# Ordering of background weight and activation preparation against the prefetch of prepared blocks in a two-level Winograd conditional-dense kernel

A Trainium2 kernel in Tile, reviewed for correctness before it was run.

## The reference

~~~python
import numpy as np
import jax
import jax.numpy as jnp
def _softmax(x, axis=-1):
    return jax.nn.softmax(x, axis=axis)
def _gelu(x):
    return jax.nn.gelu(x, approximate=True)
def _silu(x):
    return jax.nn.silu(x)
def _sigmoid(x):
    return jax.nn.sigmoid(x)
def _layernorm(x, axis=-1, eps=1e-05):
    m = jnp.mean(x, axis=axis, keepdims=True)
    v = jnp.var(x, axis=axis, keepdims=True)
    return (x - m) / jnp.sqrt(v + eps)
def _scatter_add(tgt, idx, src, axis=0):
    return tgt.at[idx].add(src)
def _segment_sum(src, seg, n):
    return jax.ops.segment_sum(src, seg, n)
kernel_name = 'mk_cond_resid_d2_seqx_r2_223f79'
def setup_inputs(seed: int=0):
    np.random.seed(seed)
    _w = jnp.asarray
    def _rec_inputs():
        import jax
        import jax.numpy as jnp
        _rk = jax.random.key(seed)
        x = -0.0003929 + 0.9999 * jax.random.normal(jax.random.fold_in(_rk, 1), (2, 2048, 512), jnp.float32)
        _lenS = 2048 - jax.random.randint(jax.random.fold_in(_rk, 7), (2,), 0, max(1, 2048 // 4) + 1, jnp.int32)
        _lenS2 = 2048 - jax.random.randint(jax.random.fold_in(_rk, 8), (2,), 0, max(1, 2048 // 4) + 1, jnp.int32)
        itok_B_0_2 = jax.random.randint(jax.random.fold_in(_rk, 11), (2,), 0, 3, jnp.int32)
        itok_B_0_63 = jax.random.randint(jax.random.fold_in(_rk, 12), (2,), 0, 64, jnp.int32)
        return (x, itok_B_0_2, itok_B_0_63)
    x, itok_B_0_2, itok_B_0_63 = _rec_inputs()
    def _L0_cond_setup():
        import jax, jax.numpy as jnp
        import numpy as np
        B, S, D, F, E = (8, 1024, 512, 2048, 5)
        def _dense(x, wi_, wo_):
            return jax.nn.relu(x @ wi_) @ wo_
        key = jax.random.key(seed)
        ks = jax.random.split(key, 9)
        sc = 0.02
        return {'hidden_states': jax.random.normal(ks[0], (B, S, D), jnp.float32), 'type_label': jax.random.randint(ks[1], (B,), 0, E, jnp.int32), 'wi': jax.random.normal(ks[2], (E, D, F), jnp.float32) * sc, 'wo': jax.random.normal(ks[3], (E, F, D), jnp.float32) * sc, 'swi': jax.random.normal(ks[4], (2, D, F), jnp.float32) * sc, 'swo': jax.random.normal(ks[5], (2, F, D), jnp.float32) * sc, 'g1': jax.random.normal(ks[6], (3 * D, D), jnp.float32) * sc, 'g2': jax.random.normal(ks[7], (D, 3), jnp.float32) * sc}
    _L0_cond_all = _L0_cond_setup()
    _L0_cond_in = {k: v for k, v in _L0_cond_all.items() if k in ('wi', 'wo', 'swi', 'swo', 'g1', 'g2')}
    del _L0_cond_all
    def _L1_cond_setup():
        import jax, jax.numpy as jnp
        import numpy as np
        NUM_CATEGORIES = 64
        INPUT_DIM = 512
        HIDDEN_DIM = 512
        B = 128
        S = 64
        key = jax.random.key(seed)
        kx, kc, kw = jax.random.split(key, 3)
        x = jax.random.normal(kx, (B, S, INPUT_DIM), dtype=jnp.float32)
        cat_ids = jax.random.randint(kc, (B,), 0, NUM_CATEGORIES, dtype=jnp.int32)
        W = 0.02 * jax.random.normal(kw, (NUM_CATEGORIES, INPUT_DIM, HIDDEN_DIM), dtype=jnp.float32)
        b = jnp.zeros((NUM_CATEGORIES, HIDDEN_DIM), dtype=jnp.float32)
        return {'x': x, 'cat_ids': cat_ids, 'W': W, 'b': b}
    _L1_cond_all = _L1_cond_setup()
    _L1_cond_in = {k: v for k, v in _L1_cond_all.items() if k in ('W', 'b')}
    del _L1_cond_all
    return {'x': x, 'itok_B_0_2': itok_B_0_2, 'itok_B_0_63': itok_B_0_63, 'L0_cond_wi': _L0_cond_in['wi'], 'L0_cond_wo': _L0_cond_in['wo'], 'L0_cond_swi': _L0_cond_in['swi'], 'L0_cond_swo': _L0_cond_in['swo'], 'L0_cond_g1': _L0_cond_in['g1'], 'L0_cond_g2': _L0_cond_in['g2'], 'L1_cond_W': _L1_cond_in['W'], 'L1_cond_b': _L1_cond_in['b']}
def reference(x, itok_B_0_2, itok_B_0_63, L0_cond_wi, L0_cond_wo, L0_cond_swi, L0_cond_swo, L0_cond_g1, L0_cond_g2, L1_cond_W, L1_cond_b):
    import jax
    import jax.numpy as jnp
    def _L0_cond_ref(hidden_states, type_label, wi, wo, swi, swo, g1, g2):
        import jax, jax.numpy as jnp
        import numpy as np
        B, S, D, F, E = (8, 1024, 512, 2048, 5)
        def _dense(x, wi_, wo_):
            return jax.nn.relu(x @ wi_) @ wo_
        x = hidden_states
        s0 = _dense(x, swi[0], swo[0])
        s1 = _dense(x, swi[1], swo[1])
        wi_sel = wi[type_label]
        wo_sel = wo[type_label]
        h = jax.nn.relu(jnp.einsum('bsd,bdf->bsf', x, wi_sel))
        eo = jnp.einsum('bsf,bfd->bsd', h, wo_sel)
        gate_in = jnp.concatenate([eo[:, 0], s0[:, 0], s1[:, 0]], axis=-1)
        w = jax.nn.softmax(jax.nn.relu(gate_in @ g1) @ g2, axis=-1)
        w = w[:, :, None, None]
        return eo * w[:, 0] + s0 * w[:, 1] + s1 * w[:, 2]
    def _L1_cond_ref(x, cat_ids, W, b):
        import jax, jax.numpy as jnp
        import numpy as np
        NUM_CATEGORIES = 64
        INPUT_DIM = 512
        HIDDEN_DIM = 512
        B = 128
        S = 64
        selected_W = W[cat_ids]
        selected_b = b[cat_ids]
        out = jnp.einsum('bsd,bdh->bsh', x, selected_W) + selected_b[:, None, :]
        return out
    x = x + _L0_cond_ref(x, itok_B_0_2, L0_cond_wi, L0_cond_wo, L0_cond_swi, L0_cond_swo, L0_cond_g1, L0_cond_g2)
    x = x + _L1_cond_ref(x, itok_B_0_63, L1_cond_W, L1_cond_b)
    return x
_drawn_inputs = setup_inputs
def setup_inputs(seed=0):
    import zlib
    import numpy as np
    out = dict(_drawn_inputs(seed))
    spreads = {'L1_cond_b': (0.0, 0.1)}
    factors = {'L0_cond_g1': 8.0, 'L0_cond_g2': 8.0}
    for name, (base, spread) in spreads.items():
        noise = np.random.default_rng([zlib.crc32(name.encode()), seed]).standard_normal(out[name].shape)
        drawn = base * np.exp(spread * noise) if base else spread * noise
        out[name] = jnp.asarray(drawn.astype(out[name].dtype))
    for name, factor in factors.items():
        out[name] = (out[name] * factor).astype(out[name].dtype)
    return out
~~~

## The kernel before

This version produced NaN or inf:

~~~text
NonfiniteError: ws_0_1_1_145 has 16384 nan elements, 25%
~~~

~~~python
from contextlib import ExitStack
import concourse.bass as bass
import concourse.tile as tile
from concourse import mybir
from concourse.masks import make_identity
from concourse._compat import with_exitstack
F32 = mybir.dt.float32
AF = mybir.ActivationFunctionType
ALU = mybir.AluOpType
AX = mybir.AxisListType
PSUM = bass.MemoryType.PSUM
DRAM = bass.MemoryType.DRAM
P = 128
TB = 1024
TQ = 256
NP = 7
ADD, SUB = ALU.add, ALU.subtract
SLOT_A = {1: 0, 2: 2, 4: 3, 3: 4, 5: 5, 6: 6, 7: 7}
SLOT_B = {1: 0, 2: 2, 3: 3, 4: 4, 5: 5, 6: 6, 7: 7}
@with_exitstack
def cond_resid_kernel(
    ctx: ExitStack,
    tc: tile.TileContext,
    x: bass.AP,
    type_label: bass.AP,
    cat_ids: bass.AP,
    wi: bass.AP,
    wo: bass.AP,
    swi: bass.AP,
    swo: bass.AP,
    g1: bass.AP,
    g2: bass.AP,
    W: bass.AP,
    bvec: bass.AP,
    out: bass.AP,
):
    nc = tc.nc
    B, S, D = x.shape
    E, _, F = wi.shape
    NCAT = W.shape[0]
    NX = g2.shape[1]
    DC = D // P
    NG = F // P // 4
    NBB = S // TB
    NB = B * NBB
    assert DC == 4 and NG == 4
    const = ctx.enter_context(tc.tile_pool(name="const", bufs=1))
    qp = ctx.enter_context(tc.tile_pool(name="q", bufs=4))
    xop = ctx.enter_context(tc.tile_pool(name="xo", bufs=2))
    wp = ctx.enter_context(tc.tile_pool(name="w", bufs=12))
    snp = ctx.enter_context(tc.tile_pool(name="sn", bufs=8))
    topp = ctx.enter_context(tc.tile_pool(name="top", bufs=6))
    yp = ctx.enter_context(tc.tile_pool(name="y", bufs=1))
    bigp = ctx.enter_context(tc.tile_pool(name="big", bufs=4))
    iop = ctx.enter_context(tc.tile_pool(name="io", bufs=2))
    small = ctx.enter_context(tc.tile_pool(name="small", bufs=1))
    ps = ctx.enter_context(tc.tile_pool(name="ps", bufs=2, space=PSUM))
    dram = ctx.enter_context(tc.tile_pool(name="dram", bufs=1, space=DRAM))
    ids = const.tile([1, 2, B], type_label.dtype, name="ids")
    nc.sync.dma_start(out=ids[:, 0, :], in_=type_label.rearrange("(o b) -> o b", o=1))
    nc.sync.dma_start(out=ids[:, 1, :], in_=cat_ids.rearrange("(o b) -> o b", o=1))
    label = [
        nc.sync.value_load(ids[0:1, 0, b : b + 1], min_val=0, max_val=E - 1)
        for b in range(B)
    ]
    cat = [
        nc.sync.value_load(ids[0:1, 1, b : b + 1], min_val=0, max_val=NCAT - 1)
        for b in range(B)
    ]
    ident = const.tile([P, P], F32, name="ident")
    make_identity(nc, ident)
    ones = const.tile([P, P], F32, name="ones")
    nc.vector.memset(ones, 1.0)
    g2_sb = const.tile([P, DC, NX], F32, name="g2_sb")
    nc.sync.dma_start(out=g2_sb, in_=g2.rearrange("(c p) n -> p c n", p=P))
    wi_v = wi.rearrange("e (c p) (r f) -> p (e c) r f", p=P, r=4)
    swi_v = swi.rearrange("e (c p) (r f) -> p (e c) r f", p=P, r=4)
    wo_v = wo.rearrange("e (r g p) d -> p (e r) g d", p=P, g=NG)
    swo_v = swo.rearrange("e (r g p) d -> p (e r) g d", p=P, g=NG)
    W_v = W.rearrange("e (c p) d -> p (e c) d", p=P)
    g1_v = g1.rearrange("(k p) d -> p k d", p=P)
    NE = 2 + B
    units = [(e, blk) for e in range(2) for blk in range(NB)]
    units += [(2 + b, b * NBB + t) for b in range(B) for t in range(NBB)]
    ws = {
        (e, kind, i): dram.tile([P, 8, 512], F32, name=f"ws_{e}_{kind}_{i}")
        for e in range(NE)
        for kind in range(2)
        for i in range(1, 8)
    }
    xs = {
        (blk, i): dram.tile([P, 8, TQ], F32, name=f"xs_{blk}_{i}")
        for blk in range(NB)
        for i in range(1, 8)
    }
    xr = {blk: dram.tile([P, 16, TQ], F32, name=f"xr_{blk}") for blk in range(NB)}
    ys = {
        (j, blk): dram.tile([P, DC, TB], F32, name=f"ys_{j}_{blk}")
        for j in range(NX)
        for blk in range(NB)
    }
    def blocks4(t, off=0):
        return t[:, off : off + 2048].rearrange(
            "p (a b c d f) -> p a b c d f", a=2, b=2, c=2, d=2
        )
    def small_bufs(tag):
        return [(bigp.tile([P, 2048], F32, tag="big", name=f"{tag}_{n}"), 0) for n in range(4)]
    def large_bufs(tag):
        a = qp.tile([P, 4096], F32, tag="q", name=f"{tag}_qa")
        b = qp.tile([P, 4096], F32, tag="q", name=f"{tag}_qb")
        return [(a, 0), (a, 2048), (b, 0), (b, 2048)]
    def sums(eng, kind, pick, put):
        s = {}
        for n in (3, 4, 5, 6, 7):
            s[n] = put(n)
        if kind == "a":
            a11, a12, a21, a22 = pick(0, 0), pick(1, 0), pick(0, 1), pick(1, 1)
            todo = [
                (s[5], a21, a22, ADD),
                (s[7], a11, a21, SUB),
                (s[6], s[5], a11, SUB),
                (s[3], a12, s[6], SUB),
            ]
        else:
            b11, b12, b21, b22 = pick(0, 0), pick(0, 1), pick(1, 0), pick(1, 1)
            todo = [
                (s[5], b12, b11, SUB),
                (s[7], b22, b12, SUB),
                (s[6], b22, s[5], SUB),
                (s[4], b21, s[6], SUB),
            ]
        for o, i0, i1, op in todo:
            yield lambda o=o, i0=i0, i1=i1, op=op: eng.tensor_tensor(o, i0, i1, op)
    def prep(eng, kind, bufs, load, store, dst, lo, lag):
        slot = SLOT_A if kind == "a" else SLOT_B
        n0 = 3 if kind == "a" else 4
        place = lambda n: slot[n] - 4
        (tr, orw), (tsm, os_), (to, oo), (tq, oq) = bufs()
        raw = blocks4(tr, orw)
        sm = tsm[:, os_ : os_ + 2048].rearrange("p (s b d f) -> p s b d f", s=4, b=2, d=2)
        o_raw = to[:, oo : oo + 2048].rearrange("p (a c s f) -> p a c s f", a=2, c=2, s=4)
        o_sum = tq[:, oq : oq + 2048].rearrange("p (n s f) -> p n s f", n=4, s=4)
        yield from load(raw, tr, orw)
        for f in sums(
            eng,
            kind,
            lambda r, c: raw[:, r, :, c, :, :],
            lambda n: sm[:, place(n), :, :, :] if 4 <= slot.get(n, 0) else None,
        ):
            f()
            yield
        for f in sums(
            eng,
            kind,
            lambda r, c: raw[:, :, r, :, c, :],
            lambda n: o_raw[:, :, :, place(n), :] if 4 <= slot.get(n, 0) else None,
        ):
            f()
            yield
        for f in sums(
            eng,
            kind,
            lambda r, c: sm[:, :, r, c, :],
            lambda n: o_sum[:, :, place(n), :] if 4 <= slot.get(n, 0) else None,
        ):
            f()
            yield
        for _ in range(lag):
            yield
        for i in range(1, 8):
            d = dst(i)
            q = slot[i]
            if q < 4:
                a, c = divmod(q, 2)
                for b in range(2):
                    store(d[:, 2 * b : 2 * b + 2, lo : lo + P], raw[:, a, b, c, :, :])
                store(d[:, 4:8, lo : lo + P], o_raw[:, a, c, :, :])
            else:
                store(
                    d[:, 0:4, lo : lo + P],
                    sm[:, q - 4, :, :, :].rearrange("p b d f -> p (b d) f"),
                )
                store(d[:, 4:8, lo : lo + P], o_sum[:, q - 4, :, :])
            yield
    def store_act(o, i):
        nc.scalar.dma_start(out=o, in_=i)
    def prep_w(e, kind, g, eng, bufs=small_bufs, lag=2):
        cols = slice(g * P, (g + 1) * P)
        def load(raw, t, off):
            if kind == 0:
                for c in range(DC):
                    if e < 2:
                        src = swi_v[:, e * DC + c, :, cols]
                    else:
                        src = wi_v[:, bass.ds(label[e - 2] * DC + c, 1), :, cols]
                        src = src.rearrange("p o r f -> p (o r) f")
                    nc.sync.dma_start(
                        out=t[:, off + c * 512 : off + (c + 1) * 512].rearrange(
                            "p (r f) -> p r f", r=4
                        ),
                        in_=src,
                    )
            else:
                if e < 2:
                    src = swo_v[:, e * 4 : e * 4 + 4, g, :]
                else:
                    src = wo_v[:, bass.ds(label[e - 2] * 4, 4), g, :]
                nc.sync.dma_start(
                    out=t[:, off : off + 2048].rearrange("p (r d) -> p r d", r=4), in_=src
                )
            for _ in range(lag):
                yield
        yield from prep(
            eng,
            "a",
            lambda: bufs(f"pw_{e}_{kind}_{g}"),
            load,
            store_act,
            lambda i: ws[e, kind, i],
            g * P,
            lag,
        )
    def prep_x(blk, h, eng, bufs=small_bufs, lag=2):
        b, t0 = divmod(blk, NBB)
        def load(raw, t, off):
            xn, pt = {}, {}
            def fetch(q):
                r0 = t0 * TB + q * TQ + h * P
                xn[q] = iop.tile([P, D], F32, tag="xn", name=f"xn_{blk}_{h}_{q}")
                nc.sync.dma_start(out=xn[q], in_=x[b, r0 : r0 + P, :])
            fetch(0)
            fetch(1)
            for _ in range(lag):
                yield
            dst = t[:, off : off + 2048].rearrange("p (c q f) -> p c q f", c=4, q=4)
            for q in range(4):
                pt = ps.tile([P, DC, P], F32, tag="m", name=f"pt_{blk}_{h}_{q}")
                for c in range(DC):
                    nc.tensor.transpose(pt[:, c, :], xn[q][:, c * P : (c + 1) * P], ident)
                nc.scalar.activation(dst[:, :, q, :], pt, AF.Copy)
                if q + 2 < 4:
                    fetch(q + 2)
                yield
            store_act(
                xr[blk][:, :, h * P : (h + 1) * P],
                t[:, off : off + 2048].rearrange("p (n f) -> p n f", f=P),
            )
        yield from prep(
            eng,
            "b",
            lambda: bufs(f"px_{blk}_{h}"),
            load,
            store_act,
            lambda i: xs[blk, i],
            h * P,
            lag,
        )
    SEQ_UP = [
        ("x", 1, 0), ("x", 1, 1), ("z", 2, 0), ("x", 6, 0), ("x", 6, 1), ("z", 2, 1),
        ("x", 7, 0), ("x", 7, 1), ("y", 5, 0), ("y", 5, 1), ("x", 4, 0), ("x", 4, 1),
        ("y", 3, 0), ("y", 3, 1),
    ]
    K_UP = [1, 2, 6, 7, 5, 4, 3]
    I_UP = [1, 6, 2, 5, 7, 4, 3]
    SEQ_DN = ["z2", "x6", "y5", "x7", "x1", "x4", "y3"]
    K_DN = [1, 2, 6, 5, 7, 4, 3]
    I_DN = [1, 2, 3, 7, 6, 5, 4]
    SNAP = {1: "a", 6: "b", 7: "c"}
    w_order = []
    for n, (e, blk) in enumerate(units):
        w_order += [(n, 0, i, k) for i in I_UP for k in K_UP]
        dn = [(n, 1, i, k) for i in I_DN for k in K_DN]
        for j in range(1, 7):
            at = dn.index((n, 1, I_DN[j], 1))
            dn.insert(at - 2, dn.pop(at))
        w_order += dn
    w_tiles, w_next = {}, [0]
    def fetch_w(upto):
        while w_next[0] < min(upto, len(w_order)):
            n, kind, i, k = w_order[w_next[0]]
            e = units[n][0]
            t = wp.tile([P, NG, P], F32, tag="w", name=f"w_{n}_{kind}_{i}_{k}")
            nc.sync.dma_start(
                out=t.rearrange("p g f -> p (g f)"), in_=ws[e, kind, i][:, SLOT_A[k], :]
            )
            w_tiles[n, kind, i, k] = t
            w_next[0] += 1
    w_used = [0]
    def used_w():
        w_used[0] += 1
        fetch_w(w_used[0] + 11)
    x_tiles = {}
    def fetch_x(n, i):
        blk = units[n][1]
        t = xop.tile([P, 8, TQ], F32, tag="xo", name=f"xo_{n}_{i}")
        nc.sync.dma_start(out=t, in_=xs[blk, i])
        x_tiles[n, i] = t
    bg = []
    def step(k=1):
        for _ in range(k):
            while bg:
                try:
                    next(bg[0][1])
                    break
                except StopIteration:
                    bg.pop(0)
    def finish(names):
        while any(name in names for name, _ in bg):
            step()
    def qtile(n, name):
        t = qp.tile([P, 4096], F32, tag="q", name=f"{name}_{n}")
        return t
    def blk_of(t, r, q):
        o = (r * 2 + q) * 1024
        return t[:, o : o + 1024].rearrange("p (g t) -> p g t", g=NG)
    INNER = {11: (0, 0), 12: (0, 1), 21: (1, 0), 22: (1, 1)}
    def up(n):
        O = {}
        plan = {
            1: ("store", 11, None),
            6: ("acc", 21, 11),
            2: ("acc", 11, 11),
            5: ("store", 22, None),
            7: ("acc", 21, 21),
            4: ("acc", 21, 21),
            3: ("acc", 12, 12),
        }
        def half(q, cc, d):
            return blk_of(O[q], *INNER[cc])[:, 2 * d : 2 * d + 2, :]
        def relu(q):
            for cc in (11, 21, 22, 12):
                v = blk_of(O[q], *INNER[cc])
                nc.scalar.activation(v, v, AF.Relu)
        for j, i in enumerate(I_UP):
            mode, dst, src = plan[i]
            if dst not in O:
                O[dst] = qtile(n, f"h{dst}")
            bank, sn = {}, {}
            def take(cc, d, p, s=None):
                if s is None:
                    if mode == "store":
                        nc.scalar.activation(half(dst, cc, d), p, AF.Copy)
                    else:
                        nc.vector.tensor_tensor(half(dst, cc, d), p, half(src, cc, d), ADD)
                elif mode == "store":
                    nc.vector.tensor_tensor(half(dst, cc, d), p, s, ADD)
                else:
                    nc.vector.tensor_tensor(s, p, s, ADD)
                    nc.gpsimd.tensor_tensor(half(dst, cc, d), half(src, cc, d), s, ADD)
            if j == 0 and n == 0:
                fetch_x(n, i)
            nxt = (n, I_UP[j + 1]) if j + 1 < NP else None
            last_use = {}
            for s, (_, k, _) in enumerate(SEQ_UP):
                last_use[k] = s
            for s, (bk, k, d) in enumerate(SEQ_UP):
                first = (bk, k) in (("x", 1), ("y", 5), ("z", 2))
                if first:
                    bank[bk, d] = ps.tile(
                        [P, 2, TQ], F32, tag=bk, name=f"u{bk}_{n}_{i}_{d}"
                    )
                p = bank[bk, d]
                wt = w_tiles[n, 0, i, k]
                for g in range(2):
                    nc.tensor.matmul(
                        p[:, g, :],
                        lhsT=wt[:, 2 * d + g, :],
                        rhs=x_tiles[n, i][:, SLOT_B[k], :],
                        start=first and g == 0,
                        stop=True,
                        skip_group_check=True,
                    )
                if last_use[k] == s:
                    used_w()
                if s == 1 and nxt:
                    fetch_x(*nxt)
                if bk == "x" and k in SNAP:
                    t = snp.tile([P, 2, TQ], F32, tag="sn", name=f"us_{n}_{i}_{k}_{d}")
                    nc.scalar.activation(t, p, AF.Copy)
                    sn[SNAP[k], d] = t
                elif bk == "z":
                    take(11, d, p, sn["a", d])
                elif k == 5:
                    take(22, d, p, sn["c", d])
                elif k == 4:
                    take(21, d, p)
                elif k == 3:
                    take(12, d, p, sn["b", d])
                step(up_rate(n, s))
            if i == 2:
                relu(11)
            elif i == 5:
                O[12] = qtile(n, "h12")
                for cc in (11, 22, 21, 12):
                    nc.gpsimd.tensor_tensor(
                        blk_of(O[12], *INNER[cc]),
                        blk_of(O[21], *INNER[cc]),
                        blk_of(O[22], *INNER[cc]),
                        ADD,
                    )
            elif i == 7:
                for cc in (11, 22, 21, 12):
                    v = blk_of(O[22], *INNER[cc])
                    nc.gpsimd.tensor_tensor(v, v, blk_of(O[21], *INNER[cc]), ADD)
            elif i == 4:
                relu(22)
                relu(21)
            elif i == 3:
                relu(12)
        return O
    def down(n, H):
        e, blk = units[n]
        y = yp.tile([P, DC, 4, TQ], F32, tag="y", name=f"y_{n}")
        plan = {
            1: ("store", 21, None),
            2: ("acc", 11, 21),
            3: ("store", 12, None),
            7: ("store", 22, None),
            6: ("acc", 21, 21),
            5: ("store", 22, None),
            4: ("acc", 21, 21),
        }
        quad = {1: 11, 2: 21, 3: 22, 7: 12, 6: 22, 5: 11, 4: 21}
        tops, bank, sn = {}, {}, {}
        def yb(q, cc):
            (m1, n1), (m2, n2) = INNER[q], INNER[cc]
            return y[:, 2 * m1 + m2, 2 * n1 + n2, :]
        def yq(q, m2):
            m1, n1 = INNER[q]
            return y[:, 2 * m1 + m2, 2 * n1 : 2 * n1 + 2, :]
        def make_tops(i):
            b = lambda cc: blk_of(H[quad[i]], *INNER[cc])
            new = lambda k: topp.tile([P, NG, TQ], F32, tag="top", name=f"t_{n}_{i}_{k}")
            t1 = tops[i, 5] = new(5)
            nc.vector.tensor_tensor(t1, b(12), b(11), SUB)
            yield
            t2 = tops[i, 6] = new(6)
            nc.vector.tensor_tensor(t2, b(22), t1, SUB)
            yield
            t3 = tops[i, 7] = new(7)
            nc.vector.tensor_tensor(t3, b(22), b(12), SUB)
            yield
            t4 = tops[i, 4] = new(4)
            nc.vector.tensor_tensor(t4, b(21), t2, SUB)
            yield
        def outer_sum(eng, o, i0, i1):
            for cc in (11, 12, 22, 21):
                bl = lambda q: blk_of(H[q], *INNER[cc])
                eng.tensor_tensor(bl(o), bl(i0), bl(i1), SUB)
                yield
        def chain(*gens):
            for g in gens:
                yield from g
        def operand(i, k):
            if k in (1, 2, 3):
                return blk_of(H[quad[i]], *INNER[{1: 11, 2: 21, 3: 22}[k]])
            return tops[i, k]
        def take(i, cc, p, s=None):
            mode, dst, src = plan[i]
            if s is None:
                if mode == "store":
                    nc.scalar.activation(yb(dst, cc), p, AF.Copy)
                else:
                    nc.vector.tensor_tensor(yb(dst, cc), p, yb(src, cc), ADD)
            elif mode == "store":
                nc.vector.tensor_tensor(yb(dst, cc), p, s, ADD)
            else:
                nc.vector.tensor_tensor(s, p, s, ADD)
                nc.vector.tensor_tensor(yb(dst, cc), yb(src, cc), s, ADD)
        def slot(i, name):
            bk, k = name[0], int(name[1])
            first = name in ("x1", "y5", "z2")
            if first:
                t = ps.tile([P, TQ], F32, tag=bk, name=f"d{bk}_{n}_{i}")
                bank[i, bk] = t
            p = bank[i, bk]
            wt = w_tiles[n, 1, i, k]
            op = operand(i, k)
            for g in range(NG):
                nc.tensor.matmul(
                    p,
                    lhsT=wt[:, g, :],
                    rhs=op[:, g, :],
                    start=first and g == 0,
                    stop=True,
                    skip_group_check=True,
                )
            used_w()
            if bk == "x" and k in SNAP:
                t = snp.tile([P, TQ], F32, tag="sn", name=f"ds_{n}_{i}_{k}")
                nc.scalar.activation(t, p, AF.Copy)
                sn[i, SNAP[k]] = t
            elif bk == "z":
                take(i, 11, p, sn[i, "a"])
            elif k == 5:
                take(i, 22, p, sn[i, "c"]) if (i, "c") in sn else None
            elif k == 4:
                take(i, 21, p)
            elif k == 3:
                take(i, 12, p, sn[i, "b"])
            if name == "x7":
                take(i, 22, bank[i, "y"], sn[i, "c"])
        for _ in make_tops(1):
            pass
        dve_jobs = {
            0: lambda: chain(make_tops(2)),
            1: lambda: chain(make_tops(3)),
            2: lambda: chain(outer_sum(nc.vector, 12, 22, 12), make_tops(7)),
            3: lambda: chain(outer_sum(nc.vector, 22, 22, 11), make_tops(6)),
            4: lambda: chain(make_tops(5)),
            5: lambda: chain(make_tops(4)),
        }
        slot(1, "x1")
        for j, i in enumerate(I_DN):
            jobs = dve_jobs[j]() if j in dve_jobs else iter(())
            if j == 1:
                for _ in outer_sum(nc.gpsimd, 11, 12, 11):
                    pass
            if j == 4:
                for _ in outer_sum(nc.gpsimd, 21, 21, 22):
                    pass
            for name in SEQ_DN:
                if name == "x1":
                    if j + 1 < NP:
                        slot(I_DN[j + 1], name)
                else:
                    slot(i, name)
                next(jobs, None)
                if j in (2, 3):
                    next(jobs, None)
                step(down_rate(n, name))
            for _ in jobs:
                pass
            if i == 6:
                for m2 in range(2):
                    nc.vector.tensor_tensor(yq(12, m2), yq(12, m2), yq(21, m2), ADD)
                    nc.vector.tensor_tensor(yq(21, m2), yq(21, m2), yq(22, m2), ADD)
            elif i == 5:
                for m2 in range(2):
                    nc.vector.tensor_tensor(yq(12, m2), yq(12, m2), yq(22, m2), ADD)
                    nc.vector.tensor_tensor(yq(22, m2), yq(22, m2), yq(21, m2), ADD)
        slot_y = 0 if e >= 2 else e + 1
        yf = y.rearrange("p c q t -> p c (q t)")
        if blk % NBB == 0:
            nc.vector.tensor_copy(gin[blk // NBB][:, slot_y, :], yf[:, :, 0])
        nc.sync.dma_start(out=ys[slot_y, blk], in_=yf)
    gin = [const.tile([P, NX, DC], F32, name=f"gin_{b}") for b in range(B)]
    gates = {}
    def gate(b):
        g1t = {}
        def fetch(k):
            g1t[k] = iop.tile([P, D], F32, tag="xn", name=f"g1_{b}_{k}")
            nc.sync.dma_start(out=g1t[k], in_=g1_v[:, k, :])
        fetch(0)
        fetch(1)
        yield
        yield
        pg = ps.tile([1, D], F32, tag="m", name=f"pg_{b}")
        n = NX * DC
        for k in range(n):
            nc.tensor.matmul(
                pg,
                lhsT=gin[b][:, k // DC, k % DC : k % DC + 1],
                rhs=g1t[k],
                start=(k == 0),
                stop=(k == n - 1),
            )
            if k + 2 < n:
                fetch(k + 2)
            yield
        hid = small.tile([1, D], F32, tag="hid", name=f"hid_{b}")
        nc.scalar.activation(hid, pg, AF.Relu)
        yield
        yield
        ph = ps.tile([P, DC], F32, tag="m", name=f"ph_{b}")
        for c in range(DC):
            nc.tensor.matmul(
                ph[:, c : c + 1],
                lhsT=hid[0:1, c * P : (c + 1) * P],
                rhs=ones[0:1, 0:1],
                start=(c == 0),
                stop=True,
                skip_group_check=True,
            )
        yield
        hT = small.tile([P, DC], F32, tag="hT", name=f"hT_{b}")
        nc.vector.tensor_copy(hT, ph)
        rbc = snp.tile([P, DC, P], F32, tag="sn", name=f"rbc_{b}")
        for c in range(DC):
            nc.vector.tensor_scalar(rbc[:, c, :], ones, hT[:, c : c + 1], None, ALU.mult)
        yield
        yield
        pl = ps.tile([P, NX], F32, tag="m", name=f"pl_{b}")
        for c in range(DC):
            nc.tensor.matmul(
                pl, lhsT=rbc[:, c, :], rhs=g2_sb[:, c, :], start=(c == 0), stop=(c == DC - 1)
            )
        yield
        logit = small.tile([P, NX], F32, tag="logit", name=f"logit_{b}")
        nc.vector.tensor_copy(logit, pl)
        mx = small.tile([P, 1], F32, tag="mx", name=f"mx_{b}")
        nc.vector.tensor_reduce(mx, logit, AX.X, ALU.max)
        nc.vector.tensor_scalar(logit, logit, mx, None, ALU.subtract)
        ex = small.tile([P, NX], F32, tag="ex", name=f"ex_{b}")
        nc.scalar.activation(ex, logit, AF.Exp)
        yield
        sm = small.tile([P, 1], F32, tag="sm", name=f"sm_{b}")
        nc.vector.tensor_reduce(sm, ex, AX.X, ALU.add)
        rs = small.tile([P, 1], F32, tag="rs", name=f"rs_{b}")
        nc.vector.reciprocal(rs, sm)
        g = small.tile([P, NX], F32, tag="g", name=f"g_{b}", bufs=2)
        nc.vector.tensor_scalar(g, ex, rs, None, ALU.mult)
        gates[b] = g
        yield
    def layer1(blk, lag):
        b, t0 = divmod(blk, NBB)
        w1 = bigp.tile([P, DC, D], F32, tag="big", name=f"w1_{blk}")
        nc.sync.dma_start(out=w1, in_=W_v[:, bass.ds(cat[b] * DC, DC), :])
        brow = small.tile([1, D], F32, tag="brow", name=f"brow_{blk}")
        nc.sync.dma_start(out=brow, in_=bvec[bass.ds(cat[b], 1), :])
        for _ in range(lag):
            yield
        for c in range(DC):
            v = w1[:, c, c * P : (c + 1) * P]
            nc.vector.tensor_tensor(v, v, ident, ADD)
        pb = ps.tile([P, D], F32, tag="m", name=f"pb_{blk}")
        nc.tensor.matmul(pb, lhsT=ones[0:1, :], rhs=brow, start=True, stop=True)
        bias = small.tile([P, D], F32, tag="bias", name=f"bias_{blk}")
        nc.vector.tensor_copy(bias, pb)
        yield
        NT = TB // P
        mixed, po = {}, {}
        def fetch(t):
            m = bigp.tile([P, 4, DC, P], F32, tag="big", name=f"mix_{blk}_{t}")
            q, h = divmod(t, 2)
            nc.sync.dma_start(
                out=m[:, 3, :, :],
                in_=xr[blk].rearrange("p (c q) t -> p c q t", c=DC)[:, :, q, h * P : (h + 1) * P],
            )
            for j in range(NX):
                nc.sync.dma_start(
                    out=m[:, j, :, :], in_=ys[j, blk][:, :, t * P : (t + 1) * P]
                )
            mixed[t] = m
        def mix(t):
            m = mixed[t]
            for j in range(NX):
                nc.vector.scalar_tensor_tensor(
                    m[:, 3, :, :], m[:, j, :, :], gates[b][:, j : j + 1], m[:, 3, :, :],
                    ALU.mult, ADD,
                )
                yield
        def mm(t):
            po[t] = ps.tile([P, D], F32, tag="m", name=f"po_{blk}_{t}")
            for c in range(DC):
                nc.tensor.matmul(
                    po[t], lhsT=mixed[t][:, 3, c, :], rhs=w1[:, c, :],
                    start=(c == 0), stop=(c == DC - 1),
                )
        def put(t):
            o = iop.tile([P, D], F32, tag="o", name=f"o_{blk}_{t}")
            nc.vector.tensor_tensor(o, po[t], bias, ADD)
            r0 = t0 * TB + t * P
            nc.scalar.dma_start(out=out[b, r0 : r0 + P, :], in_=o)
        fetch(0)
        fetch(1)
        for _ in range(lag):
            yield
        for t in range(NT):
            yield from mix(t)
            yield
            mm(t)
            yield
            if t + 2 < NT:
                fetch(t + 2)
            put(t)
            yield
    def up_rate(n, s):
        return RATE_UP.get(n, 1 if s % 2 else 0)
    def down_rate(n, name):
        return RATE_DN.get(n, 1)
    RATE_UP = {0: 1, 11: 1}
    RATE_DN = {0: 1}
    def run_now(gen):
        for _ in gen:
            pass
    def together(*gens):
        gens = list(gens)
        while gens:
            for g in list(gens):
                try:
                    next(g)
                except StopIteration:
                    gens.remove(g)
    with tc.manual_schedule():
        together(
            prep_x(0, 0, nc.vector, large_bufs, 0),
            prep_w(0, 0, 0, nc.gpsimd, small_bufs, 0),
            prep_w(0, 0, 1, nc.gpsimd, large_bufs, 0),
        )
        together(
            prep_x(0, 1, nc.vector, large_bufs, 0),
            prep_w(0, 0, 2, nc.gpsimd, large_bufs, 0),
            prep_w(0, 0, 3, nc.vector, small_bufs, 0),
        )
        fetch_w(11)
        for g in range(4):
            bg.append(("w0d", prep_w(0, 1, g, nc.vector)))
        for n, (e, blk) in enumerate(units):
            if n == 0:
                for h in range(2):
                    bg.append(("x1", prep_x(1, h, nc.gpsimd)))
            elif n in (1, 2):
                for h in range(2):
                    bg.append((f"x{n + 1}", prep_x(n + 1, h, nc.gpsimd)))
            if n == 2:
                for kind in range(2):
                    for g in range(4):
                        bg.append(("w1", prep_w(1, kind, g, nc.gpsimd)))
            if n == 4 or n == 8:
                for kind in range(2):
                    for g in range(4):
                        bg.append((f"w{2 + (n == 8)}", prep_w(2 + (n == 8), kind, g, nc.gpsimd)))
            if e == 0 and n:
                finish({f"x{n}"})
            if n in (4, 8, 10):
                finish({f"w{ {4: 1, 8: 2, 10: 3}[n]}"})
            if n > 0:
                fetch_x(n, I_UP[0])
            H = up(n)
            finish({"w0d"})
            down(n, H)
            if e >= 2:
                b = e - 2
                if blk % NBB == 0:
                    bg.append((f"g{b}", gate(b)))
                bg.append((f"l{blk}", layer1(blk, 2)))
        while bg:
            step()
_INS = [
    'x', 'itok_B_0_2', 'itok_B_0_63', 'L0_cond_wi', 'L0_cond_wo', 'L0_cond_swi',
    'L0_cond_swo', 'L0_cond_g1', 'L0_cond_g2', 'L1_cond_W', 'L1_cond_b',
]
def kernel(**inputs):
    import numpy as _np
    import concourse.bacc as _bacc
    import concourse.tile as _tile
    from concourse.bass_utils import run_bass_kernel_spmd as _run
    nc = _bacc.Bacc("TRN2", target_bir_lowering=False, num_devices=1)
    arrays, args = {}, []
    for name in _INS:
        a = _np.ascontiguousarray(inputs[name])
        arrays[f"in_{name}_dram"] = a
        args.append(
            nc.dram_tensor(
                f"in_{name}_dram", a.shape, mybir.dt.from_np(a.dtype), kind="ExternalInput"
            ).ap()
        )
    out = nc.dram_tensor("out_0_dram", inputs['x'].shape, F32, kind="ExternalOutput").ap()
    with _tile.TileContext(nc) as tc:
        cond_resid_kernel(tc, *args, out)
    r = _run(nc, [arrays], core_ids=[0])
    return r.results[0]["out_0_dram"]
~~~

## The change

The kernel prepares Winograd operand sums into DRAM scratch in background generators, while the foreground runs the up and down products and prefetches weight tiles eleven ahead. The change names each background job by the scratch it fills (`w{e}{kind}`, `x{blk}`). `fetch_w` and `fetch_x` then drain the named job before they emit a read of its scratch. The fixed `finish` points in the main loop go away, and expert 1's weights are queued earlier so that their preparation spreads over more units.

~~~diff
--- before.py
+++ after.py
@@ -274,12 +274,19 @@
             at = dn.index((n, 1, I_DN[j], 1))
             dn.insert(at - 2, dn.pop(at))
         w_order += dn
     w_tiles, w_next = {}, [0]
+    queued = set()
+    def ready(name):
+        if name in queued:
+            finish({name})
+        return name in queued
     def fetch_w(upto):
         while w_next[0] < min(upto, len(w_order)):
             n, kind, i, k = w_order[w_next[0]]
             e = units[n][0]
+            if not ready(f"w{e}{kind}"):
+                return
             t = wp.tile([P, NG, P], F32, tag="w", name=f"w_{n}_{kind}_{i}_{k}")
             nc.sync.dma_start(
                 out=t.rearrange("p g f -> p (g f)"), in_=ws[e, kind, i][:, SLOT_A[k], :]
             )
@@ -291,12 +298,16 @@
         fetch_w(w_used[0] + 11)
     x_tiles = {}
     def fetch_x(n, i):
         blk = units[n][1]
+        ready(f"x{blk}")
         t = xop.tile([P, 8, TQ], F32, tag="xo", name=f"xo_{n}_{i}")
         nc.sync.dma_start(out=t, in_=xs[blk, i])
         x_tiles[n, i] = t
     bg = []
+    def later(name, gen):
+        queued.add(name)
+        bg.append((name, gen))
     def step(k=1):
         for _ in range(k):
             while bg:
                 try:
@@ -702,40 +713,30 @@
             prep_x(0, 1, nc.vector, large_bufs, 0),
             prep_w(0, 0, 2, nc.gpsimd, large_bufs, 0),
             prep_w(0, 0, 3, nc.vector, small_bufs, 0),
         )
+        queued.update({"w00", "x0"})
+        for g in range(4):
+            later("w01", prep_w(0, 1, g, nc.vector))
         fetch_w(11)
-        for g in range(4):
-            bg.append(("w0d", prep_w(0, 1, g, nc.vector)))
         for n, (e, blk) in enumerate(units):
-            if n == 0:
+            if n < 3:
                 for h in range(2):
-                    bg.append(("x1", prep_x(1, h, nc.gpsimd)))
-            elif n in (1, 2):
-                for h in range(2):
-                    bg.append((f"x{n + 1}", prep_x(n + 1, h, nc.gpsimd)))
-            if n == 2:
+                    later(f"x{n + 1}", prep_x(n + 1, h, nc.gpsimd))
+            new = {1: 1, 4: 2, 8: 3}.get(n)
+            if new:
                 for kind in range(2):
                     for g in range(4):
-                        bg.append(("w1", prep_w(1, kind, g, nc.gpsimd)))
-            if n == 4 or n == 8:
-                for kind in range(2):
-                    for g in range(4):
-                        bg.append((f"w{2 + (n == 8)}", prep_w(2 + (n == 8), kind, g, nc.gpsimd)))
-            if e == 0 and n:
-                finish({f"x{n}"})
-            if n in (4, 8, 10):
-                finish({f"w{ {4: 1, 8: 2, 10: 3}[n]}"})
+                        later(f"w{new}{kind}", prep_w(new, kind, g, nc.gpsimd))
             if n > 0:
                 fetch_x(n, I_UP[0])
             H = up(n)
-            finish({"w0d"})
             down(n, H)
             if e >= 2:
                 b = e - 2
                 if blk % NBB == 0:
-                    bg.append((f"g{b}", gate(b)))
-                bg.append((f"l{blk}", layer1(blk, 2)))
+                    later(f"g{b}", gate(b))
+                later(f"l{blk}", layer1(blk, 2))
         while bg:
             step()
 _INS = [
     'x', 'itok_B_0_2', 'itok_B_0_63', 'L0_cond_wi', 'L0_cond_wo', 'L0_cond_swi',
~~~

## The check

The check is the build for the chip, then a run in the instruction-level simulator with its race detector on. The run must end, and the outputs must be finite and agree with the reference within bounds. The ways it can end:

A. it passes
B. a data race: two accesses to the same memory (SBUF, PSUM or DRAM) that nothing orders, a PSUM bank conflict among them
C. a semaphore race: a wait that different increments can meet, or an increment or clear that is not ordered with a wait and can change what the wait sees
D. deadlock or hang: instructions wait on each other for ever, whether the build finds the cycle, the simulator stops, or the run times out
E. NaN or inf turns up in an output or on the way
F. wrong values: finite, but they differ from the reference by more than the check allows
G. a read of memory that was never written or still holds another tile's data, or an access out of bounds
H. the build refuses the kernel: no space, an operand or instruction that the hardware rules do not allow, or a check of the builder such as low-precision accumulation
I. the chip stops the program with an error

## The review, before the run

**Scratch `ws`, the buffer that failed.** `prep_w` writes it through `store_act`; `fetch_w` reads it on the sync queue. Tile orders the read after the store only if the store is emitted first.
- The old failure was 16384 of 65536 elements, one 128-column group. That is g=3 of `ws[0,1,1]`, read by the look-ahead before the fourth generator had stored.
- Look-ahead first reaches index 49 when `w_used` is 39, about step 78 of up(0). The four `w01` generators need 4×23 = 92 steps.
- Now `ready("w01")` runs `finish`, which emits the remaining steps first. `later("w01", ...)` comes before `fetch_w(11)`, so the name is known.

**Every other name.**
- Look-ahead reaches `w10` at the end of down(3) and `w11` in up(4); both are queued at n=1.
- It reaches `w20` at the end of down(7), queued at n=4, and `w30` at the end of down(9), queued at n=8.
- `x1`, `x2` and `x3` are queued at n=0, 1 and 2, and each is first read one unit later.
- The early `return` in `fetch_w` is therefore never taken, so no `w_tiles` lookup misses.

**Re-entry.** No background generator calls `fetch_w`, `fetch_x` or `finish`; the `fetch` names in `prep_x`, `gate` and `layer1` are local. A generator cannot be resumed while running.

**Slots and deadlock.**
- Background jobs run one at a time in FIFO order. The changed part, n<8, moves only `big`, `xn` and `m` tiles, which the foreground never uses.
- From n=8 the background queue starts empty and has the same order as before, so `gate`'s shared `sn` tile falls where the earlier build accepted it. At most six foreground `sn` tiles are live, plus `rbc`, against eight.
- `w` holds 11 live of 12. `top` needs at most six. `layer1` holds `w1` plus two mix tiles of four `big` slots.
- No tile was added, so space is unchanged.

**PSUM.**
- Each `x`, `y` or `z` tile has its own bank. Only `first and g == 0` starts a group. The second half of an up tile finds cleared bits and overwrites, as the Trainium skill's "PSUM — Partial Sum Buffer" page describes.
- In down, x1 of the next product sits in the other `x` buffer while x4 of the current one accumulates.
- A drain inside `slot`, between matmul and snapshot, touches only the `m` banks.

**Algebra after the old stopping point.**
- Up: O21=P1+P6, O11=P1+P2, O12=O21+P5+P3, O22=P5+P1+P6+P7, and O21 then gains P7 and P4. Each ReLU follows the last update of its quadrant.
- Down: H11 becomes T1 after product 1, H12 becomes T3 after T1 has read it, H22 becomes T2 after product 3, and H21 becomes T4 after product 2.
- At j=2, two job steps per slot emit eight steps before `slot(7, "x1")` reads H12.
- `y5` has no snapshot c yet; `take(i, 22, bank[i, "y"], ...)` runs at x7, before y3 adds to that bank.
- The Y21/Y22/Y12 updates after products 6 and 5 precede the takes of products 5 and 4.
- The `dn.insert(at - 2, ...)` order matches SEQ_DN.

**Layouts and uninitialised reads.** All eight slots of each `ws` and `xs` block are stored, for every g or h. `xr` is filled from the unmodified raw tile. `ys` slots 0, 1, 2 match the gate concatenation. `gin` has its three slots before `gate(b)`, and `layer1` follows it in the queue. Adding `ident` to the diagonal blocks of `w1` gives the residual.

**Numerics.** Everything is fp32, with two Winograd levels and a max-subtracted softmax.

**Least trusted place.** `finish` emitting a burst in the middle of `up` or `slot`, with all later down, gate and `layer1` code unproved by the earlier run. By the trace, every read follows its write in emission order.

A 0.86, B 0.03, C 0.01, D 0.03, E 0.02, F 0.03, G 0.01, H 0.01, I 0.00
Forecast: A

## The result

The version passed the check. It also gave the right result on a Trainium2 chip.

## Why

**The look-ahead into `ws[0,1,*]`.** This is the place the earlier run decides: it died on `ws_0_1_1_145` with 16384 NaN elements, 25%.

- One tile read, `ws[e, kind, i][:, SLOT_A[k], :]`, covers 128×512 = 65536 elements. A quarter of it is one 128-column group, which is one `g` of `prep_w`.
- A weight generator has 2+12+2+7 = 23 yields, and its first store comes on the 17th resumption. The g=3 store of `ws[0,1,1]` therefore falls on background step 3×23+17 = 86.
- Index 49 of `w_order` is the first down weight. It is fetched when `w_used` reaches 39, in the sixth product of `up(0)` at s=7, after 5×14+7 = 77 steps.
- The old read was thus emitted before the last quarter was stored, and `finish({"w0d"})` after `up(n)` came too late. An order tracker can only tie a read to a write already emitted.

`fetch_w` now asks `if not ready(f"w{e}{kind}")`, and `ready` runs `finish({name})` first. All four generators are emitted before the read, whatever the step rates are.

**`x3`, which the reordering itself exposes.** Expert 1's eight weight generators are now queued at n=1, ahead of `x3` at n=2.

- An x generator has 6+12+2+7 = 27 yields. Unit 1 adds 54+184 = 238 steps of work, unit 2 adds 54, and each unit steps 49+49 = 98 times. At n=3, 238+54−196 = 96 steps remain, and all 54 of `x3` are among them.
- `ready(f"x{blk}")` in `fetch_x` drains them before the load of `xs`. Dropping `finish({f"x{n}"})` without that line would have loaded blocks with no store emitted (not run).

**Names known in time.** `queued.update({"w00", "x0"})` precedes `fetch_w(11)`. Without it `ready("w00")` is false, `fetch_w` returns, and the first `w_tiles` lookup in `up(0)` has no entry (not run). The names `w10` to `w31` are queued at n=1, 4 and 8, each well before the look-ahead reaches units 4, 8 and 10, so the early `return` is not taken. By the counts, `finish` has nothing left to do for those names.

**A drain in the middle of a product.** The prep jobs that `finish` drains use `big`, `xn` and `m` tiles, while the foreground holds `w`, `xo`, `q`, `sn`, `top`, `y` and its own PSUM tags. A prep generator waits only for slots whose last users were emitted before it. No generator calls `fetch_w`, `fetch_x` or `finish`, so none is resumed while it runs. A background job that fetched weights itself could break this.

**PSUM sums.** An up tile fills one 2 KiB bank with two column halves, and `start=first and g == 0` clears the bank's bits once. Setting `start=first` for both halves would clear the first half's bits, and in the `x` and `y` banks the next matmul into that half would overwrite it. The result would be finite and wrong (not run).

**What is not settled.** The guard and the new queue order changed together, and no run separates them. The earlier run stopped in the up/down weights of unit 0. The pass and the chip run are therefore the only evidence from a run for the later units, the gate and `layer1`, and they test them as a whole.

## On a chip

The simulator fills unwritten memory with NaN, which is how the earlier version was caught; what stale DRAM scratch holds on a chip is not shown, so the same early read might there return finite bytes. The Trainium skill's "PSUM — Partial Sum Buffer" page says PSUM data and bits persist from one kernel to the next, so the chip also starts from a state that a simulator pass need not cover. For this version the run on the chip gave the right result.

## The review in hindsight

The forecast was right. The deciding step was the count for `ws[0,1,1]`: "Look-ahead first reaches index 49 when `w_used` is 39, about step 78 of up(0). The four `w01` generators need 4×23 = 92 steps." It explains the 25% in the old message and shows that `ready("w01")` acts exactly there. Checking that each name is queued before its first read closed the silent `return`.

Two gaps are real, though neither changes the result. "`later("w01", ...)` comes before `fetch_w(11)`, so the name is known" is true of `w01` but leaves out `w00`: `fetch_w(11)` reaches only `w00`, and the line that matters before it is `queued.update({"w00", "x0"})`.

The `x3` case was passed over with "first read one unit later". Being queued a unit earlier is not being stored: 96 steps are still pending at n=3, and only the drain in `fetch_x` makes that read safe.

## What to carry to other kernels

When background jobs write a buffer that a look-ahead reads, count the emitted steps up to the first read against the steps up to the last store; a drain at a phase boundary can be too late if the look-ahead crosses it. Putting the drain at the read, keyed by the buffer's name, takes the step rate out of that count; the read must still be ordered after the stores. Then check that every name is registered before its first read, and recount the queue wherever jobs were reordered, because a job moved ahead can delay another past its reader.
